# A change to a kernel

A Trainium2 kernel in raw Bass. Each change is traced through the code before it is run; then its result is given, and at the end why.

## The inputs

From the reference program:

~~~python
kernel_name = 'mk_prb_d1_jaxref_r8_66ae17'
_drawn_inputs = setup_inputs
def setup_inputs(seed: int=0):
    np.random.seed(seed)
    _w = jnp.asarray
    def _L0_attn_setup():
        import jax, jax.numpy as jnp
        import numpy as np
        HIDDEN = 256
        HEADS = 16
        HEAD_DIM = HIDDEN // HEADS
        NEG = -10000000000.0
        key = jax.random.key(seed)
        k1, k2, k3 = jax.random.split(key, 3)
        x = jax.random.normal(k1, (2, 256, HIDDEN), dtype=jnp.float32)
        w_qkv = jax.random.normal(k2, (HIDDEN, 3 * HIDDEN), dtype=jnp.float32) / np.sqrt(HIDDEN)
        w_out = jax.random.normal(k3, (HIDDEN, HIDDEN), dtype=jnp.float32) / np.sqrt(HIDDEN)
        return {'x': x, 'w_qkv': w_qkv, 'w_out': w_out}
    _L0_attn_in = _L0_attn_setup()
    def _L0_ffn_setup():
        import jax, jax.numpy as jnp
        import numpy as np
        BF16 = jnp.bfloat16
        E4M3 = jnp.float8_e4m3fn
        FEATURES = 256
        HIDDEN = 1024
        B, S = (4, 256)
        def _qdot(x, w, out_dtype=BF16):
            return jnp.dot(x.astype(E4M3), w.astype(E4M3), preferred_element_type=out_dtype)
        key = jax.random.key(seed)
        k1, k2, k3 = jax.random.split(key, 3)
        x = jax.random.normal(k1, (B, S, FEATURES), dtype=BF16)
        w_gating = jax.random.normal(k2, (2, FEATURES, HIDDEN), dtype=jnp.float32) / np.sqrt(FEATURES)
        w_linear = jax.random.normal(k3, (HIDDEN, FEATURES), dtype=jnp.float32) / np.sqrt(HIDDEN)
        return {'x': x, 'w_gating': w_gating, 'w_linear': w_linear}
    _L0_ffn_in = _L0_ffn_setup()
    _d = {'L0_attn_x': _L0_attn_in['x'], 'L0_attn_w_qkv': _L0_attn_in['w_qkv'], 'L0_attn_w_out': _L0_attn_in['w_out'], 'L0_ffn_w_gating': _L0_ffn_in['w_gating'], 'L0_ffn_w_linear': _L0_ffn_in['w_linear']}
    _x0 = _d['L0_attn_x']
    _d['L0_attn_x'] = jax.random.normal(jax.random.fold_in(jax.random.key(seed), 1), (16, 256, 256), dtype=_x0.dtype)
    del _x0
    return _d
def setup_inputs(seed=0):
    import zlib
    import numpy as np
    out = dict(_drawn_inputs(seed))
    spreads = {}
    factors = {}
    for name, (base, spread) in spreads.items():
        noise = np.random.default_rng([zlib.crc32(name.encode()), seed]).standard_normal(out[name].shape)
        drawn = base * np.exp(spread * noise) if base else spread * noise
        out[name] = jnp.asarray(drawn.astype(out[name].dtype))
    for name, factor in factors.items():
        out[name] = (out[name] * factor).astype(out[name].dtype)
    return out
~~~

## The kernel

This version passes the check below. Parts that the changes do not touch are left out, as marked.

~~~python
from contextlib import ExitStack
import concourse.bass as bass
from concourse import mybir
F32 = mybir.dt.float32
F32R = mybir.dt.float32r
BF16 = mybir.dt.bfloat16
FP8 = mybir.dt.float8e4
ALU = mybir.AluOpType
ACT = mybir.ActivationFunctionType
AXIS_X = mybir.AxisListType.X
P = 128
EPS = 1e-5
MASKED = -1e30
def attention_ffn(nc, x, w_qkv, w_out, w_gating, w_linear, out):
    B, S, D = x.shape
    H = 16
    DH = D // H
    HID = w_linear.shape[0]
    KD = D // P
    TILES = B * S // P
    CT = 4
    C = CT * P
    CHUNKS = TILES // CT
    J = HID // P
    QT = S // P
# ... lines 26 to 28 left out
    GROUPS = 4
    LAST = B - 1
# ... lines 31 to 37 left out
    xt_store = nc.dram_tensor("xt_store", (B, P, 2 * KD, S), F32, kind="Internal").ap()
    ctx = ExitStack()
    with ctx:
# ... lines 41 to 44 left out
        xres = sb("xres", [P, TILES, D], F32)
        stack = [sb(f"stack{i}", [P, PAIRS, QT, 2, P], F32R) for i in range(NB)]
        arena = sb("arena", [P, UNITS, 2, 512], F32)
        wg_raw = arena[:, :, :, :].rearrange("p n e b -> p (n e b)")[:, 0:2 * KD * HID].rearrange("p (g k n) -> p g k n", g=2, k=KD)
        wl_raw = arena[:, :, :, :].rearrange("p n e b -> p (n e b)")[:, 2 * KD * HID:2 * KD * HID + J * D].rearrange("p (j n) -> p j n", j=J)
        w_raw = sb("w_raw", [P, KD, 4 * D], F32)
        wq_part = sb("wq_part", [P, 2, KD, 4 * D], F32R)
        wg8 = sb("wg8", [P, 2, KD, HID], FP8)
        wl8 = sb("wl8", [P, J, D], FP8)
        xn = sb("xn", [P, CT, D], F32)
        xt_part = sb("xt_part", [P, 2, KD, C], F32R)
        x8 = sb("x8", [P, 2, KD, C], FP8)
        gate = sb("gate", [P, 2, C], BF16)
        act8 = sb("act8", [P, 2, J, C], FP8)
        ffn = sb("ffn", [P, 2, 2, D], BF16)
# ... lines 60 to 67 left out
        xs = [sb(f"xs{i}", [P, 2, KD, S], F32R) for i in range(2)]
        qk_part = sb("qk_part", [P, 2, QT, 4, P], F32R)
        spare = qk_part[0:2 * DH, 0, 0, :, :].bitcast(F32).rearrange("p (t a) s -> p t a s", a=2)
        v_aug = [sb(f"v_aug{i}", [P, QT, H, 2 * DH], F32) for i in range(3)]
        row_max = sb("row_max", [P, 2, 32], F32)
        max_rows = sb("max_rows", [P, 2, 32], F32)
        y = [w_raw[:, 0, i * QT * D:(i + 1) * QT * D].rearrange("p (t d) -> p t d", t=QT) for i in range(2)]
        causal = sb("causal", [P, QT, P], BF16)
# ... lines 76 to 81 left out
        ps = ctx.enter_context(nc.psum_tensor("ps", [P, 8, 512], F32))
        gate_ps, up_ps, xt_ps = [ps[:, i, :] for i in (0, 1)], [ps[:, i, :] for i in (2, 3)], [ps[:, i, :] for i in (4, 5)]
        max_ps, misc = ps[:, 3:6, :], ps[:, 6:8, :]
        down_ps = [misc[:, 0, :], misc[:, 1, :]]
        x0_in = [sem(f"x0_in{i}") for i in range(2)]
        x_in = [sem(f"x_in{i}") for i in range(CHUNKS - 1)]
# ... lines 88 to 94 left out
        xt_ready, xt_hi, x8_done, xt_lo, xt_stored = sem("xt_ready"), sem("xt_hi"), sem("x8_done"), sem("xt_lo"), sem("xt_stored")
        gate_ready, up_ready, gelu_done, act_done = sem("gate_ready"), sem("up_ready"), sem("gelu_done"), sem("act_done")
        down_ready, ffn_done, residual_done = sem("down_ready"), sem("ffn_done"), sem("residual_done")
# ... lines 98 to 100 left out
        qk_lo = [sem(f"qk_lo{i}") for i in range(2)]
# ... lines 102 to 107 left out
        exp_ready, exp_done = sem("exp_ready"), sem("exp_done")
        p_masked = [sem(f"p_masked{i}") for i in range(2)]
        pv_ready, o_by_q_done = sem("pv_ready"), sem("o_by_q_done")
        den_done, o_norm_done = sem("den_done"), sem("o_norm_done")
        ot_ready, ot_hi, ot_lo, ot_used = sem("ot_ready"), sem("ot_hi"), sem("ot_lo"), sem("ot_used")
        y_copied, y_done, y_summed = sem("y_copied"), sem("y_done"), sem("y_summed")
# ... lines 114 to 117 left out
        def qk_bank(b, u):
            return ps[:, 4 + u, :] if b == 0 else misc[:, u, :]
        def v_bank(b):
            return ps[:, 4, :] if b == 0 else misc[:, 0 if b <= 2 else 1, :]
# ... lines 122 to 127 left out
        def has(b):
            return 0 <= b < B
        def turned(b, c):
            return 2 * b + c + 1
        def pv_bank(b, c):
            if 2 * b + c == 2 * LAST + 1:
                return ps[:, 5, :]
            return misc[:, 1 if 2 * b + c >= 2 * LAST - 1 else 0, :]
        def out_bank(b):
            return ps[:, 3, :] if b == LAST else ps[:, 4, :] if b == LAST - 1 else misc[:, 0, :]
# ... lines 138 to 140 left out
        def _(sp):
            def load_x(c, n, done):
                sp.dma_start(xres[:, c * CT:(c + n) * CT, :], x_tiles[:, c * CT:(c + n) * CT, :]).then_inc(done, 16)
            for i in range(2):
                half = slice(i * CT // 2, (i + 1) * CT // 2)
                sp.dma_start(xres[:, half, :], x_tiles[:, half, :]).then_inc(x0_in[i], 16)
# ... lines 147 to 156 left out
            def store_xt(c):
                sp.wait_ge(xt_lo, KD * (c + 1))
# ... lines 159 to 163 left out
            sp.dma_start(w_raw[:, :, 0:3 * D], w_qkv.rearrange("(k p) n -> p k n", p=P)).then_inc(wq_in, 16)
            sp.dma_start(w_raw[:, :, 3 * D:4 * D], w_out.rearrange("(k p) n -> p k n", p=P)).then_inc(wq_in, 16)
            load_x(4, 1, x_in[3])
            def load_ahead(c):
                if c + 4 < CHUNKS:
# ... lines 169 to 175 left out
            for c in range(1, CHUNKS - 2):
                store_xt(c)
                load_ahead(c)
            def load_xs(b):
                if b >= 2:
                    sp.wait_ge(v_ready, b - 1)
                if b == 2:
                    sp.wait_ge(xt_stored, 16 * B)
                sp.dma_start(xs[b % 2][:, :, :, :].rearrange("p a k s -> p (a k) s").bitcast(F32),
                             xt_store[b]).then_inc(xs_in[b % 2], 16)
            def fill_stack(b, g):
                sp.wait_ge(qk_lo[g], b + 1)
                if b >= NB:
                    sp.wait_ge(exp_ready, 2 * (GROUPS * (b - NB) + 2 * (g + 1)))
# ... lines 190 to 198 left out
            def store_y(b):
                sp.wait_ge(*((y_summed, b - LAST + 3) if b >= LAST - 2 else (y_done, b + 1)))
                sp.dma_start(out_tiles[b], y[b % 2][:, :, :]).then_inc(y_stored[b % 2], 16)
            sp.wait_ge(xt_stored, 16 * (B - 4))
            load_xs(0)
            load_xs(1)
            store_xt(CHUNKS - 2)
            store_xt(CHUNKS - 1)
# ... lines 207 to 212 left out
            for s in range(B + 3):
                if has(s - 1) and s < B:
                    place_max(s - 1, 1)
                if s >= 1 and has(s + 1):
                    fill_stack(s + 1, 0)
                    fill_stack(s + 1, 1)
                if has(s):
# ... lines 220 to 222 left out
                if has(s + 3):
                    load_xs(s + 3)
                if has(s - 3):
                    store_y(s - 3)
            for i in range(2):
                sp.wait_ge(y_stored[i], 16 * (B // 2))
        @block.gpsimd
        def _(pool):
# ... lines 231 to 241 left out
            def find_rstd(c):
                pool.wait_ge(stats_done, c + 1)
                settled(pool)
                nc.gpsimd.tensor_scalar(var_eps[:], mean_var[:, :, 1], EPS, None, ALU.add).then_inc(eps_added, 1)
# ... lines 246 to 249 left out
            def normalize(c, i):
                pool.wait_ge(rstd_done, c + 1)
                pool.wait_ge(xt_ready, KD * c)
                return nc.gpsimd.tensor_scalar(xn[:, i, :], xres[:, c * CT + i, :], mean_var[:, i, 0:1], rstd[:, i:i + 1],
# ... lines 254 to 256 left out
            def add_ffn(c, i):
                pool.wait_ge(ffn_done, 2 * c + i + 1)
                t = c * CT + 2 * i
                nc.gpsimd.tensor_tensor(xres[:, t:t + 2, :], xres[:, t:t + 2, :], ffn[:, i], ALU.add).then_inc(residual_done, 1)
            def split_wq(i):
                cols = slice(i * D, (i + 1) * D)
                pool.wait_ge(wq_hi_done, i + 1)
                for k in range(KD):
                    last = nc.gpsimd.tensor_tensor(by_row(wq_part[:, 1, k, cols], i), by_head(w_raw[:, k, cols], i),
                                                   by_row(wq_part[:, 0, k, cols].bitcast(F32), i), ALU.subtract)
                last.then_inc(wq_split, 1)
            def make_masks():
# ... lines 269 to 273 left out
                for half in range(2):
                    part = above[64 * half:64 * half + 64, :]
                    last = nc.gpsimd.affine_select(part, part, pattern=[[-1, 64]], compare_op=ALU.is_ge,
                                                   fill=MASKED, base=0, channel_multiplier=1)
                    link(last)
# ... lines 279 to 282 left out
            def make_spare():
                link(nc.gpsimd.memset(spare[:, :, :, :], 0.0))
                for u in range(2):
                    for row, t, side, first, many, value in ((0, 0, 0, 0, 64, MASKED), (0, 0, 1, 64, 64, 1.0), (1, 1, 0, 0, 64, MASKED),
                                                             (1, 1, 1, 64, 64, 1.0), (DH - 1, 0, 1, 0, P, -1.0), (DH - 1, 1, 1, 0, P, -1.0)):
                        part = spare[:, t, side, first:first + many]
                        last = nc.gpsimd.affine_select(part, part, pattern=[[0, many]], compare_op=ALU.not_equal, fill=value,
                                                       base=-(DH * u + row), channel_multiplier=1)
                        if u == 0 or row < DH - 1 or t == 0:
                            link(last)
                last.then_inc(spare_made, 1)
            make_masks()
            for c in range(CHUNKS):
                if c >= 2:
                    add_ffn(c - 2, 1)
                if c + 2 < CHUNKS:
                    find_rstd(c + 2)
                if c == 0:
# ... lines 301 to 310 stand in the diff
                    split_wq(c - 2)
            add_ffn(CHUNKS - 2, 1)
            def mask(b, c, ii):
                h = GROUPS * b + 2 * c + ii
                pool.wait_ge(exp_done, 2 * h + 1)
                width = 2 * P if ii else P
# ... lines 317 to 319 left out
                pool.wait_ge(exp_done, 2 * h + 2)
# ... lines 321 to 323 left out
            def split_ot(b, c):
                pool.wait_ge(ot_hi, 2 * b + c + 1)
                nc.gpsimd.tensor_tensor(ot_part[b % 2][:, 1, c, :], ot_raw[:, c, :], ot_part[b % 2][:, 0, c, :].bitcast(F32),
                                        ALU.subtract).then_inc(ot_lo, 1)
            def add_x(b):
                pool.wait_ge(y_copied, b + 1)
                nc.gpsimd.tensor_tensor(y[b % 2][:, :, :], y[b % 2][:, :, :], xres[:, b * QT:(b + 1) * QT, :], ALU.add).then_inc(y_done, 1)
            mask(0, 0, 0)
            mask(0, 0, 1)
            mask(0, 1, 0)
# ... lines 334 to 341 stand in the diff
                    split_ot(s - 2, 0)
                    mask(s - 1, 1, 0)
                    split_ot(s - 2, 1)
                    continue
                if has(s - 3):
                    add_x(s - 3)
                mask(s - 1, 1, 0)
                split_ot(s - 2, 0)
# ... lines 350 to 360 stand in the diff
                return xres[:, bass.ds(c * CT + i, 1), :].rearrange("p a d -> p (a d)")
            def find_stats(c, i):
                if c == 0 and i % 2 == 0:
                    dve.wait_ge(x0_in[i // 2], 16)
                elif i == 0:
                    dve.wait_ge(x_in[c - 1], 16)
# ... lines 367 to 369 left out
            def aggregate(c):
                dve.wait_ge(stats_step, c + 1)
                settled(dve)
                for i in range(CT):
                    last = nc.vector.bn_aggr(mean_var[:, i, :], stats[:, i, :])
                last.then_inc(stats_done, 1)
            def normalize(c, i):
                if i == 0:
                    dve.wait_ge(rstd_done, c + 1)
                    if c != 0:
                        dve.wait_ge(xt_ready, KD * c)
# ... lines 381 to 384 left out
            def split_xt(c, k):
                dve.wait_ge(xt_hi, KD * c + k + 1)
                nc.vector.tensor_tensor(xt_part[:, 1, k, :], xt_ps[k][:], xt_part[:, 0, k, :].bitcast(F32),
                                        ALU.subtract).then_inc(xt_lo, 1)
# ... lines 389 to 391 left out
            for i in range(CT):
                find_stats(0, i)
            aggregate(0)
            for i in range(CT):
                normalize(0, i)
            dve.wait_ge(wg_in[0], 16)
# ... lines 398 to 405 stand in the diff
                                        qk_part[:, g, :, QHI:KLO, :].bitcast(F32), ALU.subtract).then_inc(qk_lo[g], 1)
            def multiply(c, j):
                dve.wait_ge(gelu_done, J * c + j + 1)
                dve.wait_ge(up_ready, J * c + j + 1)
                settled(dve)
                nc.vector.tensor_tensor(act8[:, c % 2, j, :], up_ps[j % 2][:], gate[:, j % 2, :], ALU.mult, saturate=False).then_inc(act_done, 1)
            for j in range(J):
                multiply(0, j)
                if j == 0:
                    aggregate(1)
                if j == 1:
                    dve.wait_ge(wg_in[1], 16)
# ... lines 418 to 425 stand in the diff
            aggregate(2)
            for j in range(J):
                multiply(1, j)
                if j in (0, 1):
                    split_xt(1, j)
                if j == 2:
                    for i in range(2):
                        normalize(2, i)
                if 3 <= j <= 4:
                    for i in range(2):
# ... lines 436 to 449 stand in the diff
                    if c + 2 < CHUNKS and j in (2, 3):
                        for i in range(2):
                            find_stats(c + 2, 2 * (j - 2) + i)
                    if c + 2 < CHUNKS and j == 4:
                        aggregate(c + 2)
                    if c + 1 < CHUNKS and j in (4, 6):
                        split_xt(c + 1, j // 2 - 2)
                    if c + 2 < CHUNKS and j >= 6:
# ... lines 458 to 464 stand in the diff
                heads, width = (2, 2 * P) if ii else (4, P)
                to = row_max[:, c, 0:2 * PAIRS].rearrange("p (u h t) -> p t u h", t=QT, u=2)
                nc.vector.tensor_reduce(to[:, ii, :, 4 - heads:4], max_ps[:, 0:2, :].rearrange("p e (h k) -> p e h k", k=width),
                                        axis=AXIS_X, op=ALU.max).then_inc(max_done, 1)
                dve.wait_ge(max_ready, 2 * g + 2)
                for i in range(2):
                    col = PAIRS * ii + QT * i + 1
                    last = nc.vector.tensor_tensor_reduce(
                        masked[:, i, :], max_ps[:, 2, i * 2 * P:(i + 1) * 2 * P],
                        causal[:, :, :].rearrange("p a k -> p (a k)"), 1.0, -3e38,
                        ALU.add, ALU.max, row_max[:, c, col:col + 1])
                last.then_inc(max_done, 1)
            def turn_max(b, c):
                dve.wait_ge(max_done, 2 * (GROUPS * b + 2 * (c + 1)))
# ... lines 479 to 483 left out
            def o_to_rows(b, c):
                dve.wait_ge(pv_ready, 2 * b + c + 1)
                nc.vector.transpose(o_by_q, pv_bank(b, c)).then_inc(o_by_q_done, 1)
            def normalize_o(b, c):
                done = 2 * b + c + 1
                o = o_by_q.rearrange("p (k e) -> p k e", e=2 * DH)
                dve.wait_ge(o_by_q_done, done)
                nc.vector.reciprocal(r_den[:, :], o[:, :, DH]).then_inc(den_done, 1)
                dve.wait_ge(den_done, done)
                nc.vector.tensor_tensor(o_norm[:, :].rearrange("p (k u d) -> p u k d", u=2, d=DH),
                                        o.rearrange("p (u k) e -> p u k e", u=2)[:, :, :, 0:DH],
                                        r_den[:, :].rearrange("p (u k) -> p u k", u=2).unsqueeze(3).broadcast_to([P, 2, S // 32, DH]),
                                        ALU.mult).then_inc(o_norm_done, 1)
                dve.wait_ge(o_norm_done, done)
                if b >= 1:
                    dve.wait_ge(ot_lo, done - 2)
                nc.vector.transpose(ot_raw[:, c, :], o_norm[:, :]).then_inc(ot_ready, 1)
            def round_o(b, c):
                dve.wait_ge(ot_ready, 2 * b + c + 1)
                dve.wait_ge(ot_lo, 2 * b + c)
                dve.wait_ge(ot_used, 2 * b + c - 3)
                nc.vector.tensor_copy(ot_part[b % 2][:, 0, c, :], ot_raw[:, c, :]).then_inc(ot_hi, 1)
            def split_o(b, c):
                dve.wait_ge(ot_hi, 2 * b + c + 1)
                dve.wait_ge(ot_lo, 2 * b + c)
                nc.vector.tensor_tensor(ot_part[b % 2][:, 1, c, :], ot_raw[:, c, :], ot_part[b % 2][:, 0, c, :].bitcast(F32),
                                        ALU.subtract).then_inc(ot_lo, 1)
            def sum_y(b):
                dve.wait_ge(ot_used, 2 * b + 2)
                dve.wait_ge(y_stored[b % 2], 16 * (b // 2))
# ... lines 514 to 519 stand in the diff
            find_max(0, 1, 0)
            split_qk(2, 0)
            find_max(0, 1, 1)
            turn_max(0, 1)
            find_max(1, 0, 0)
            split_qk(2, 1)
            find_max(1, 0, 1)
# ... lines 527 to 530 left out
            for s in range(2, B):
                o_to_rows(s - 2, 0)
                find_max(s, 0, 0)
                normalize_o(s - 2, 0)
                if has(s + 1):
                    split_qk(s + 1, 0)
                    split_qk(s + 1, 1)
                find_max(s, 0, 1)
                turn_max(s, 0)
                o_to_rows(s - 2, 1)
                find_max(s, 1, 0)
# ... lines 542 to 559 stand in the diff
            def cast_x(c, k):
                act.wait_ge(xt_ready, KD * c + k + 1)
                settled(act)
                nc.scalar.copy(x8[:, c % 2, k, :], xt_ps[k][:], saturate=False).then_inc(x8_done, 1)
            def round_xt(c, k):
                if c >= 1 and k == 0:
                    act.wait_ge(xt_stored, 16 * (C // S) * c)
                nc.scalar.copy(xt_part[:, 0, k, :], xt_ps[k][:]).then_inc(xt_hi, 1)
            def gelu(c, j):
                act.wait_ge(gate_ready, J * c + j + 1)
                if J * c + j >= 2:
                    act.wait_ge(act_done, J * c + j - 1)
                nc.scalar.activation(gate[:, j % 2, :], gate_ps[j % 2][:], ACT.Gelu_apprx_tanh).then_inc(gelu_done, 1)
            def copy_ffn(c, i):
# ... lines 574 to 580 stand in the diff
                cols = slice(i * D, (i + 1) * D)
                for k in range(KD):
                    last = nc.scalar.copy(by_row(wq_part[:, 0, k, cols], i), by_head(w_raw[:, k, cols], i))
                last.then_inc(wq_hi_done, 1)
            def copy_qk(b, g):
                act.wait_ge(qk_ready[g], b + 1)
                if b == 0:
                    act.wait_ge(stack_spare, 16 * NB)
                if b >= 1:
                    act.wait_ge(stacked[g], 48 * b)
                made = qk_bank(b, g).rearrange("p (a t s) -> p t a s", a=2, t=QT)
                nc.scalar.copy(qk_part[:, g, :, QHI:KLO, :], made).then_inc(qk_hi[g], 1)
            def evacuate_v(b):
# ... lines 594 to 598 left out
                nc.scalar.copy(v_aug[b % 3][:, :, :, 0:DH], v_bank(b).rearrange("p (t h d) -> p t h d", t=QT, h=H)).then_inc(v_done, 1)
            def exponent(b, c, ii):
                h = GROUPS * b + 2 * c + ii
# ... lines 602 to 604 left out
                nc.scalar.activation(arena[:, 3 * c + 2 * ii, :, :], exp_banks(b, ii)[:, 0:2, :], ACT.Exp).then_inc(exp_done, 1)
                act.wait_ge(exp_ready, 2 * h + 2)
                nc.scalar.activation(arena[:, 3 * c + 1, ii, :], exp_banks(b, ii)[:, 2, :], ACT.Exp).then_inc(exp_done, 1)
            def round_ot(b, c):
                act.wait_ge(ot_ready, 2 * b + c + 1)
                if b == 0:
                    act.wait_ge(xt_stored, 16 * B)
                else:
                    if b >= 2:
                        act.wait_ge(ot_used, 2 * b + c - 3)
                nc.scalar.copy(ot_part[b % 2][:, 0, c, :], ot_raw[:, c, :]).then_inc(ot_hi, 1)
            def copy_y(b):
                act.wait_ge(ot_used, 2 * b + 2)
                if b >= 2:
                    act.wait_ge(y_stored[b % 2], 16 * (b // 2))
                nc.scalar.copy(y[b % 2][:, :, :], out_bank(b).rearrange("p (t d) -> p t d", t=QT)).then_inc(y_copied, 1)
# ... lines 621 to 627 stand in the diff
                rows = slice(2 * i, 2 * i + 2)
                act.wait_ge(wl_in, 16)
                nc.scalar.copy(wl8[:, rows, :], wl_raw[:, rows, :], saturate=False).then_inc(wl_cast, 1)
            for j in range(J):
                gelu(0, j)
                if j == 2:
                    half = slice(HID // 2, HID)
                    act.wait_ge(wg_in[1], 16)
                    nc.scalar.copy(wg8[:, 0, :, half], wg_raw[:, 0, :, half], saturate=False).then_inc(wg_cast[1], 1)
                if j in (3, 4):
                    cast_wl(j - 3)
                if j == 5:
                    cast_x(1, 0)
                    cast_x(1, 1)
                if j >= 6:
                    cast_wl(j - 4)
# ... lines 644 to 655 stand in the diff
                        copy_ffn(c - 1, 0)
                    if 2 <= c <= 5 and j == 2:
                        round_wq(c - 2)
                    if c == CHUNKS - 1 and j in (0, 2):
# ... lines 660 to 668 stand in the diff
            evacuate_v(1)
            copy_qk(2, 0)
            copy_qk(2, 1)
            evacuate_v(2)
            exponent(0, 0, 0)
            exponent(0, 0, 1)
            exponent(0, 1, 0)
            for s in range(2, B):
                exponent(s - 2, 1, 1)
                if has(s + 1):
# ... lines 679 to 686 stand in the diff
                    evacuate_v(s + 1)
                if has(s - 3):
                    copy_y(s - 3)
                round_ot(s - 2, 0)
                exponent(s - 1, 1, 0)
                round_ot(s - 2, 1)
            exponent(LAST - 1, 1, 1)
            exponent(LAST, 0, 0)
# ... lines 695 to 700 stand in the diff
        def _(pe):
            def transpose_x(c, k):
                if k == 0:
                    pe.wait_ge(xn_done, c + 1)
                if 1 <= c <= 2 and k == 0:
                    pe.wait_ge(xn_by_pool, c)
                if c >= 1:
                    pe.wait_ge(xt_lo, KD * (c - 1) + k + 1)
                for i in range(CT):
                    last = nc.tensor.transpose(xt_ps[k][:, i * P:(i + 1) * P], xn[:, i, k * P:(k + 1) * P], ident[:])
                last.then_inc(xt_ready, 1)
            pe.wait_ge(consts, 1)
            def keep_warm(n):
                for i in range(n):
                    nc.tensor.transpose(gate_ps[1][:, 0:P], ident[:], ident[:])
# ... lines 716 to 722 stand in the diff
                if c == 0 and j == J // 2:
                    pe.wait_ge(wg_cast[1], 2)
                if j == 0:
                    pe.wait_ge(x8_done, KD * (c + 1))
                if J * c + j >= 2:
                    pe.wait_ge(gelu_done, J * c + j - 1)
                    settled(pe)
                for k in range(KD):
                    last = nc.tensor.matmul(gate_ps[j % 2][:], wg8[:, 0, k, j * P:(j + 1) * P], x8[:, c % 2, k, :],
                                            start=(k == 0), stop=(k == KD - 1))
                last.then_inc(gate_ready, 1)
                if J * c + j >= 2:
                    pe.wait_ge(act_done, J * c + j - 1)
                    settled(pe)
                for k in range(KD):
                    last = nc.tensor.matmul(up_ps[j % 2][:], wg8[:, 1, k, j * P:(j + 1) * P], x8[:, c % 2, k, :],
                                            start=(k == 0), stop=(k == KD - 1))
                last.then_inc(up_ready, 1)
            def down(c, piece):
                i, t, late = piece // 4, piece // 2 % 2, piece % 2
                if piece < 2:
                    pe.wait_ge(act_done, J * c + J // 2 * (piece + 1))
                if c == 0 and piece < 2:
                    pe.wait_ge(wl_cast, 2 * (piece + 1))
# ... lines 747 to 754 stand in the diff
            TERMS = [(a, z, kt) for a, z in ((0, 0), (0, 1), (1, 0)) for kt in range(KD)]
            def project_qk(b, u):
                if u == 0:
                    pe.wait_ge(xs_in[b % 2], 16 * (b // 2 + 1))
                for s in range(2):
                    col = s * D + u * P
                    for i, (a, z, kt) in enumerate(TERMS):
                        last = nc.tensor.matmul(qk_bank(b, u)[:, s * S:(s + 1) * S], wq_part[:, a, kt, col:col + P],
                                                xs[b % 2][:, z, kt, :], start=(i == 0), stop=(i == len(TERMS) - 1))
                last.then_inc(qk_ready[u], 1)
            def project_v(b):
                for t in range(QT):
                    for i, (a, z, kt) in enumerate(TERMS):
                        last = nc.tensor.matmul(v_bank(b)[:, t * D:(t + 1) * D], xs[b % 2][:, z, kt, t * P:(t + 1) * P],
                                                wq_part[:, a, kt, 2 * D:3 * D], start=(i == 0), stop=(i == len(TERMS) - 1))
                last.then_inc(v_ready, 1)
            for c in range(CHUNKS):
                for j in range(J):
                    gate_up(c, j)
                    if c >= 1:
                        down(c - 1, j)
                    for k in range(KD):
                        if c + 1 < CHUNKS and j == turn_places(c)[k]:
                            transpose_x(c + 1, k)
                    if c == CHUNKS - 1 and j == 0:
                        pe.wait_ge(wq_split, 4)
                        pe.wait_ge(xt_lo, KD * CHUNKS)
                        project_qk(0, 0)
                    if c == CHUNKS - 1 and j == 2:
                        project_qk(0, 1)
# ... lines 785 to 793 stand in the diff
                nc.tensor.matmul(max_ps[:, bank, :].rearrange("p (h k) -> p h k", k=width)[:, :, first:first + 64],
                                 pick[rows, i, :], above[rows, :].unsqueeze(1).broadcast_to([64, heads, 64]),
                                 start=(i == 0), stop=False, skip_group_check=True)
            def scores(maxima, exps):
                if maxima:
                    b, c, ii = maxima
                    g = GROUPS * b + 2 * c + ii
# ... lines 801 to 809 left out
                    for i in range(heads):
                        for u in range(2):
                            rows = slice(64 * u, 64 * u + ROW)
                            last = nc.tensor.matmul(max_ps[:, u, i * width:(i + 1) * width],
# ... lines 814 to 816 left out
                    last.then_inc(max_ready, 1)
                if exps:
                    eb, ec, ei = exps
                    h = GROUPS * eb + 2 * ec + ei
# ... lines 821 to 823 left out
                    if eb == LAST and ei == 0:
                        pe.wait_ge(*((max_done, 2 * GROUPS * B) if ec == 0 else (exp_done, 2 * h - 3)))
                    elif h >= 1:
                        pe.wait_ge(exp_done, 2 * h - (3 if eb == LAST else 1))
                    heads, width, kt = (2, 2 * P, 0) if ei else (4, P, 1)
                    for i in range(heads):
                        for u in range(2):
                            rows = slice(64 * u, 64 * u + ROW + 1)
                            last = nc.tensor.matmul(exp_banks(eb, ei)[:, u, i * width:(i + 1) * width],
                                                    est[rows, 4 * ec + 4 - heads + i, kt, 1, :],
                                                    est[rows, 4 * ec + 4 - heads + i, kt:QT, 0, :],
                                                    start=True, stop=True)
                    last.then_inc(exp_ready, 1)
                if maxima and g >= 1:
                    pe.wait_ge(max_done, 2 * g)
                if exps and eb == LAST:
                    pe.wait_ge(exp_done, 2 * h - 2)
                elif exps and h >= 1:
                    pe.wait_ge(exp_done, 2 * h)
# ... lines 843 to 856 left out
            def times_v(b, c):
                va = v_aug[b % 3]
                pe.wait_ge(p_masked[c], GROUPS * (b + 1))
                if c == 0:
                    pe.wait_ge(v_done, b + 1)
                for u in range(2):
                    for kt in range(QT):
                        for i in range(HG):
                            if kt == 0:
                                cols = arena[:, 3 * c + 1 + i // 2, u, i % 2 * S:(i % 2 + 1) * S]
                            else:
                                cols = arena[:, 3 * c, u, i * P:(i + 1) * P]
                            last = nc.tensor.matmul(pv_bank(b, c)[32 * i:32 * i + 32, u * S + kt * P:(u + 1) * S],
                                                    va[:, kt, 2 * (HG * c + i) + u, :], cols,
                                                    start=(kt == 0), stop=(kt == QT - 1), tile_position=(0, 32 * i),
                                                    skip_group_check=True)
                last.then_inc(pv_ready, 1)
            def project_out(b, c):
                pe.wait_ge(ot_lo, 2 * b + c + 1)
                for t in range(QT):
                    for i, (a, z) in enumerate(((0, 0), (0, 1), (1, 0))):
                        last = nc.tensor.matmul(out_bank(b)[:, t * D:(t + 1) * D], ot_part[b % 2][:, z, c, t * P:(t + 1) * P],
                                                wq_part[:, a, c, 3 * D:4 * D], start=(c == t == i == 0), stop=(c == 1 and i == 2),
                                                skip_group_check=True)
                last.then_inc(ot_used, 1)
            def project_last(c):
                for z, waits in ((0, ot_hi), (1, ot_lo)):
                    pe.wait_ge(waits, 2 * LAST + c + 1)
                    for t in range(QT):
                        for a in range(2 - z):
                            last = nc.tensor.matmul(out_bank(LAST)[:, t * D:(t + 1) * D], ot_part[LAST % 2][:, z, c, t * P:(t + 1) * P],
# ... lines 888 to 893 stand in the diff
            pe.wait_ge(qk_lo[1], 1)
            scores((0, 0, 0), None)
            pe.wait_ge(ffn_done, 2 * (CHUNKS - 1))
            project_qk(1, 1)
            scores((0, 0, 1), None)
            pe.wait_ge(qk_lo[0], 2)
# ... lines 900 to 902 left out
            project_qk(2, 0)
            scores((0, 1, 1), None)
            pe.wait_ge(qk_lo[1], 2)
            project_qk(2, 1)
            scores((1, 0, 0), None)
            pe.wait_ge(qk_lo[0], 3)
            project_v(2)
            scores((1, 0, 1), (0, 0, 0))
            pe.wait_ge(qk_lo[1], 3)
            for i in range(6):
                nc.tensor.transpose(misc[:, 1, 0:P], ident[:], ident[:])
# ... lines 914 to 916 left out
            times_v(0, 0)
            for s in range(2, B):
                scores((s, 0, 0), (s - 2, 1, 1))
                if has(s + 1):
                    pe.wait_ge(o_by_q_done, turned(s - 2, 0))
                    project_qk(s + 1, 0)
                    pe.wait_ge(v_done, s + 1)
                    project_qk(s + 1, 1)
# ... lines 925 to 934 stand in the diff
                    pe.wait_ge(qk_lo[1], s + 2)
                    project_v(s + 1)
                if has(s - 3):
                    pe.wait_ge(o_by_q_done, turned(s - 2, 1))
                    for c in range(2):
                        project_out(s - 3, c)
                scores((s, 1, 1), (s - 1, 1, 0))
                pe.wait_ge(*((y_copied, s - 2) if s >= 3 else (o_by_q_done, turned(s - 2, 1))))
                times_v(s - 1, 0)
            scores(None, (LAST - 1, 1, 1))
            scores(None, (LAST, 0, 0))
            scores(None, (LAST, 0, 1))
            pe.wait_ge(v_done, B)
# ... lines 948 to 959 stand in the diff
                project_last(c)
_INS = ["L0_attn_x", "L0_attn_w_qkv", "L0_attn_w_out", "L0_ffn_w_gating", "L0_ffn_w_linear"]
_OUTS = [((16, 256, 256), "float32")]
def kernel(**inputs):
    import numpy as _np
    import concourse.bacc as _bacc
# ... lines 966 to 980 left out
~~~

## The check

Each version is built for the chip and then run in the instruction-level simulator with its race detector on. The run must end, and the outputs must be finite and agree with the reference within bounds. A version can fail by a data race, a semaphore race, a deadlock, NaN or inf, wrong values, a read of memory that it has not written, or a refusal by the build. The simulator fills memory that was never written with NaN and refuses most reads of bytes that still belong to an earlier tile.

## Change 1, to the kernel above

~~~diff
--- before.py
+++ after.py
@@ -301,10 +301,9 @@
                     normalize(2, 2)
                     normalize(2, 3).then_inc(xn_by_pool, 1)
                 if c == 1:
-                    make_spare()
-                if c == 1:
                     pool.wait_ge(wq_in, 32)
                     nc.gpsimd.tensor_scalar(w_raw[:, :, 0:D], w_raw[:, :, 0:D], Q_SCALE, None, ALU.mult).then_inc(wq_scaled, 1)
+                    make_spare()
                 if c >= 1:
                     add_ffn(c - 1, 0)
                 if 2 <= c <= 5:
@@ -334,8 +333,7 @@
             for s in range(2, B):
                 mask(s - 2, 1, 1)
                 if s == LAST:
-                    for i in range(2):
-                        add_ffn(CHUNKS - 1, i)
+                    add_ffn(CHUNKS - 1, 0)
                 mask(s - 1, 0, 0)
                 mask(s - 1, 0, 1)
                 if s == LAST:
@@ -350,11 +348,12 @@
                 split_ot(s - 2, 1)
             mask(LAST - 1, 1, 1)
             mask(LAST, 0, 0)
-            add_x(LAST - 3)
             mask(LAST, 0, 1)
             mask(LAST, 1, 0)
             mask(LAST, 1, 1)
+            split_ot(LAST - 1, 1)
             split_ot(LAST, 0)
+            add_ffn(CHUNKS - 1, 1)
         @block.vector
         def _(dve):
             def tile(c, i):
@@ -398,8 +397,11 @@
             for i in range(2):
                 part = slice(i * HID // 4, (i + 1) * HID // 4)
                 nc.vector.tensor_copy(wg8[:, :, :, part], wg_raw[:, :, :, part], saturate=False).then_inc(wg_cast[0], 1)
+            dve.wait_ge(xt_ready, 2)
+            nc.vector.tensor_copy(x8[:, 0, 1, :], xt_ps[1][:], saturate=False).then_inc(x8_done, 1)
             for i in range(CT):
                 find_stats(1, i)
+            split_xt(0, 0)
             def split_qk(b, g):
                 dve.wait_ge(qk_hi[g], b + 1)
                 nc.vector.tensor_tensor(qk_part[:, g, :, QLO:KLO + 1:3, :], qk_bank(b, g).rearrange("p (a t s) -> p t a s", a=2, t=QT),
@@ -418,8 +420,9 @@
                     half = slice(HID // 2, HID)
                     nc.vector.tensor_copy(wg8[:, 1, :, half], wg_raw[:, 1, :, half], saturate=False).then_inc(wg_cast[1], 1)
                 if j in (2, 3):
-                    split_xt(0, j - 2)
                     normalize(1, j - 2)
+                if j == 3:
+                    split_xt(0, 1)
                 if j >= J - 2:
                     for i in range(2):
                         find_stats(2, 2 * (j - J + 2) + i)
@@ -436,14 +439,13 @@
                         find_stats(3, 2 * (j - 3) + i)
                 if j == 5:
                     aggregate(3)
-                if j == 6:
-                    split_xt(2, 0)
                 if j == 7:
                     normalize(3, 0)
-            split_xt(2, 1)
             for c in range(2, CHUNKS):
                 for j in range(J):
                     multiply(c, j)
+                    if c == 2 and j < KD:
+                        split_xt(2, j)
                     if c + 1 < CHUNKS and j <= 1:
                         for i in (((1, 2), (3,)) if c == 2 else ((2,), (3,)))[j]:
                             normalize(c + 1, i)
@@ -458,7 +460,6 @@
                         normalize(c + 2, j - 6)
                     if c == CHUNKS - 1 and j in (1, 3):
                         split_qk(0, j // 2)
-            split_qk(1, 0)
             def find_max(b, c, ii):
                 g = GROUPS * b + 2 * c + ii
                 dve.wait_ge(max_ready, 2 * g + 1)
@@ -514,6 +515,7 @@
                 nc.vector.tensor_tensor(y[b % 2][:, :, :], out_bank(b).rearrange("p (t d) -> p t d", t=QT),
                                         xres[:, b * QT:(b + 1) * QT, :], ALU.add).then_inc(y_summed, 1)
             find_max(0, 0, 0)
+            split_qk(1, 0)
             split_qk(1, 1)
             find_max(0, 0, 1)
             turn_max(0, 0)
@@ -542,18 +544,24 @@
                 normalize_o(s - 2, 1)
                 find_max(s, 1, 1)
                 turn_max(s, 1)
-            for c in range(2):
-                o_to_rows(LAST - 1, c)
-                normalize_o(LAST - 1, c)
-                round_o(LAST - 1, c)
-                split_o(LAST - 1, c)
+            o_to_rows(LAST - 1, 0)
+            normalize_o(LAST - 1, 0)
+            round_o(LAST - 1, 0)
+            split_o(LAST - 1, 0)
+            dve.wait_ge(y_done, LAST - 3)
+            dve.wait_ge(y_copied, LAST - 2)
+            nc.vector.tensor_tensor(y[(LAST - 3) % 2][:, :, :], y[(LAST - 3) % 2][:, :, :],
+                                    xres[:, (LAST - 3) * QT:(LAST - 2) * QT, :], ALU.add).then_inc(y_done, 1)
+            o_to_rows(LAST - 1, 1)
+            normalize_o(LAST - 1, 1)
             o_to_rows(LAST, 0)
             normalize_o(LAST, 0)
-            sum_y(LAST - 2)
             o_to_rows(LAST, 1)
             normalize_o(LAST, 1)
+            sum_y(LAST - 2)
             split_o(LAST, 1)
             sum_y(LAST - 1)
+            dve.wait_ge(residual_done, 2 * CHUNKS)
             sum_y(LAST)
         @block.scalar
         def _(act):
@@ -574,7 +582,7 @@
                 act.wait_ge(down_ready, 2 * c + i + 1)
                 if c >= 1:
                     act.wait_ge(residual_done, 2 * c + i - 1)
-                nc.scalar.copy(ffn[:, i], down_ps[i].rearrange("p (t d) -> p t d", t=2)).then_inc(ffn_done, 1)
+                nc.scalar.copy(ffn[:, i], (misc[:, 0, :] if c == CHUNKS - 1 else down_ps[i]).rearrange("p (t d) -> p t d", t=2)).then_inc(ffn_done, 1)
             def round_wq(i):
                 if i == 0:
                     act.wait_ge(wq_scaled, 1)
@@ -621,7 +629,6 @@
             act.wait_ge(consts, 1)
             nc.scalar.activation(gate[:, 1, 0:4], ident[:, 0:4], ACT.Gelu_apprx_tanh)
             cast_x(0, 0)
-            cast_x(0, 1)
             round_xt(0, 0)
             round_xt(0, 1)
             def cast_wl(i):
@@ -644,12 +651,13 @@
             for c in range(1, CHUNKS):
                 for j in range(J):
                     gelu(c, j)
-                    if c == 1 and j < KD:
-                        round_xt(1, j)
+                    if c <= 2 and j < KD:
+                        round_xt(c, j)
                     if c + 1 < CHUNKS and j - 1 in turn_places(c):
                         k = turn_places(c).index(j - 1)
                         cast_x(c + 1, k)
-                        round_xt(c + 1, k)
+                        if c >= 2:
+                            round_xt(c + 1, k)
                     if c >= 2 and j == 0:
                         copy_ffn(c - 2, 1)
                     if j == 4:
@@ -660,9 +668,8 @@
                         copy_qk(0, j // 2)
                     if c == CHUNKS - 1 and j == 4:
                         evacuate_v(0)
-                    if c == CHUNKS - 1 and j == 6:
-                        copy_qk(1, 0)
             copy_ffn(CHUNKS - 2, 1)
+            copy_qk(1, 0)
             copy_qk(1, 1)
             act.wait_ge(act_done, J * CHUNKS)
             nc.scalar.activation(gate[:, 1, 0:4], ident[:, 0:4], ACT.Exp)
@@ -679,8 +686,7 @@
                     copy_qk(s + 1, 0)
                     copy_qk(s + 1, 1)
                 else:
-                    for i in range(2):
-                        copy_ffn(CHUNKS - 1, i)
+                    copy_ffn(CHUNKS - 1, 0)
                 exponent(s - 1, 0, 0)
                 exponent(s - 1, 0, 1)
                 if has(s + 1):
@@ -695,6 +701,8 @@
             exponent(LAST, 0, 1)
             exponent(LAST, 1, 0)
             exponent(LAST, 1, 1)
+            copy_ffn(CHUNKS - 1, 1)
+            round_ot(LAST - 1, 1)
             round_ot(LAST, 0)
             round_ot(LAST, 1)
         @block.tensor
@@ -716,7 +724,7 @@
             keep_warm(WARM_UP)
             transpose_x(0, 0)
             transpose_x(0, 1)
-            keep_warm(12)
+            keep_warm(6)
             def gate_up(c, j):
                 if c == 0 and j in (0, 2):
                     pe.wait_ge(wg_cast[0], j // 2 + 1)
@@ -747,8 +755,9 @@
                 if c >= 1 and piece % 4 == 0:
                     pe.wait_ge(ffn_done, 2 * (c - 1) + i + 1)
                 tok = (2 * i + t) * P
+                bank = misc[:, 0, :] if c == CHUNKS - 1 else down_ps[i]
                 for j in range(J // 2 * late, J // 2 * (late + 1)):
-                    last = nc.tensor.matmul(down_ps[i][:, t * D:(t + 1) * D], act8[:, c % 2, j, tok:tok + P], wl8[:, j, :],
+                    last = nc.tensor.matmul(bank[:, t * D:(t + 1) * D], act8[:, c % 2, j, tok:tok + P], wl8[:, j, :],
                                             start=(j == 0), stop=(j == J - 1))
                 if piece % 4 == 3:
                     last.then_inc(down_ready, 1)
@@ -785,9 +794,6 @@
                     if c == CHUNKS - 1 and j == 4:
                         pe.wait_ge(qk_lo[0], 1)
                         project_v(0)
-                    if c == CHUNKS - 1 and j == 6:
-                        pe.wait_ge(ffn_done, 2 * (CHUNKS - 2) + 1)
-                        project_qk(1, 0)
             def put_mask(bank, rows, heads, i):
                 width = 512 // heads
                 first = width - P + 64 * i
@@ -888,6 +894,8 @@
                                                     wq_part[:, a, c, 3 * D:4 * D], start=(c == t == z == a == 0), stop=(c == z == 1),
                                                     skip_group_check=True)
                 last.then_inc(ot_used, 1)
+            pe.wait_ge(ffn_done, 2 * (CHUNKS - 2) + 1)
+            project_qk(1, 0)
             pe.wait_ge(act_done, J * CHUNKS)
             pe.wait_ge(spare_made, 1)
             pe.wait_ge(v_done, 1)
@@ -925,10 +933,10 @@
                 else:
                     pe.wait_ge(v_done, B)
                     pe.wait_ge(o_by_q_done, turned(s - 2, 0))
-                    for piece in range(J):
+                    for piece in range(J // 2):
                         down(CHUNKS - 1, piece)
                 scores((s, 0, 1), (s - 1, 0, 0))
-                pe.wait_ge(*((qk_lo[0], s + 2) if has(s + 1) else (ffn_done, 2 * CHUNKS)))
+                pe.wait_ge(*((qk_lo[0], s + 2) if has(s + 1) else (ffn_done, 2 * CHUNKS - 1)))
                 times_v(s - 2, 1)
                 scores((s, 1, 0), (s - 1, 0, 1))
                 if has(s + 1):
@@ -948,12 +956,16 @@
             times_v(LAST - 1, 1)
             scores(None, (LAST, 1, 0))
             scores(None, (LAST, 1, 1))
+            pe.wait_ge(o_by_q_done, turned(LAST - 1, 0))
+            for piece in range(J // 2, J):
+                down(CHUNKS - 1, piece)
             pe.wait_ge(o_by_q_done, turned(LAST - 1, 1))
             times_v(LAST, 0)
+            pe.wait_ge(exp_done, 2 * (GROUPS * B - 1))
+            times_v(LAST, 1)
+            pe.wait_ge(ffn_done, 2 * CHUNKS)
             for c in range(2):
                 project_out(LAST - 2, c)
-            pe.wait_ge(exp_done, 2 * (GROUPS * B - 1))
-            times_v(LAST, 1)
             for c in range(2):
                 project_out(LAST - 1, c)
             for c in range(2):
~~~

### Trace

1. The diff, hunk by hunk.
   - Pool: `make_spare()` moves behind the Q scaling.
   - Pool: `add_ffn(7, 1)` moves to the tail, `add_x(12)` goes, and `split_ot(14, 1)` is new (`ffn_done`, `residual_done`, `y_done`, `ot_lo`).
   - DVE start: it casts `xt_ps[1]` (bank 5) into `x8[:, 0, 1, :]` with `x8_done`, and `split_xt(0, 0)` moves earlier.
   - DVE: `split_xt(0, 1)`, `split_xt(2, *)` and `split_qk(1, 0)` move later.
   - DVE tail: the y(12) addition is written out, `round_o`/`split_o(14, 1)` go, `sum_y` calls are reordered, and a `residual_done` wait is added.
   - ACT: `copy_ffn` of chunk 7 reads `misc[:, 0, :]`, and `cast_x(0, 1)` is removed.
   - ACT: `round_xt(2, *)` moves to c = 2, `copy_qk(1, 0)` moves later, chunk 7's second copy and `round_ot(14, 1)` go to the tail.
   - PE: fewer warm transposes, `down` of chunk 7 uses bank 6 only, its second half moves to the tail, `project_qk(1, 0)` moves past the loop, and `times_v(15, 1)` goes ahead of `project_out(13)`.

2. Constants: D=256, KD=2, TILES=32, CHUNKS=8, J=8, QT=2, GROUPS=4, LAST=15. `ps` banks 4 and 5 are `xt_ps[0]` and `xt_ps[1]`; banks 6 and 7 are `misc`.

3. `make_spare` writes `spare`, a view of `qk_part`. ACT's `copy_qk(0, g)` waits on `stack_spare`, and PE waits `spare_made` before scores. The filling DMA lines are left out. The block keeps its own `.then_inc(spare_made, 1)` and only becomes later, so nothing here changes which count is met.

4. The new DVE cast: `dve.wait_ge(xt_ready, 2)`, then a read of bank 5 and an increment of `x8_done`. PE's `gate_up(0, 0)` waits `x8_done` 2, met by exactly ACT's `cast_x(0, 0)` and this one. The next increment, `cast_x(1, 0)`, comes after `gelu(0, 5)`, which needs that gate to have run. The fp8 output is in SBUF, so the operand is legal. Counts are sound.

5. Does removing `cast_x(0, 1)` take a wait with it? Its body began `act.wait_ge(xt_ready, KD * c + k + 1)`, for (0, 1) a wait for 2. The ACT order now is `cast_x(0, 0)` (waits `xt_ready` 1), `round_xt(0, 0)`, `round_xt(0, 1)`. The whole of `round_xt` is printed: its only wait is `if c >= 1 and k == 0: act.wait_ge(xt_stored, ...)`, which does not apply at c = 0. The copy then reads `xt_ps[k][:]`, here all 512 columns of bank 5.

6. Who writes bank 5? PE runs `transpose_x(0, 0)`, whose last transpose raises `xt_ready` to 1, then `transpose_x(0, 1)`, four transposes into `xt_ps[1]`, raising it to 2. ACT has seen only 1. `settled(act)` sits within `cast_x(0, 0)`, ahead of its copy; its body is left out, but the call precedes both rounds and takes no k. The earlier ACT waits on `consts` precede even that. So PE's writes of bank 5 and ACT's read of it have no edge between them.

7. Could an indirect edge exist? DVE's wait for 2 orders only DVE. `xt_hi` runs from ACT to DVE, the wrong way. PE waits for nothing of `round_xt(0, 0)` before `transpose_x(0, 1)`. Two ACT copies of 512 columns may give PE time to finish, but elapsed time orders nothing. The race stands on every schedule as a missing edge.

8. A second fault in the same place: ACT's `round_xt(0, 1)` and DVE's new cast both read bank 5, on all partitions. DVE awaits `wg_in` and `xt_ready` 2, ACT awaits neither, and neither engine waits for the other. The Trainium skill's "PSUM — Partial Sum Buffer" counts two engines reading one bank and quadrant at once as a collision. `split_xt(0, 0)` waits `xt_hi` 1 only, and reads bank 4 after ACT's two reads of it, so that one is ordered.

9. The other round moves: `round_xt(1, j)` runs after both `cast_x(1, *)` at c = 0, j = 5. `round_xt(2, j)` at c = 2 follows both casts of chunk 2 in c = 1, so `xt_ready` 6 has been seen. DVE's `split_xt(2, j)` waits `xt_hi` 5 and 6, and `transpose_x(3, k)` waits `xt_lo` 5 and 6. For c ≥ 3 each round still follows its own cast. Only the (0, 1) pair lost its guard.

10. `split_xt(0, 1)` comes after DVE's own cast of bank 5, so `transpose_x(1, 1)`, waiting `xt_lo` 2, is behind every chunk 0 reader. `copy_qk(1, 0)` waits `qk_ready[0]` 2, from `project_qk(1, 0)`, now after the chunk loop and behind `ffn_done` 15-1=14+1-... this count needs care: `2 * (CHUNKS - 2) + 1` is 13, given by `copy_ffn(6, 0)`, the last user of bank 6. ACT reaches that without the moved copy.

11. Tail, bank 6: `times_v(14, 0)` writes it, `o_to_rows(14, 0)` gives `o_by_q_done` 29, and PE waits 29 before pieces 4 to 7. `copy_ffn(7, 1)` reads it and gives `ffn_done` 16, awaited before `project_out(13)`. Pieces 0 to 3 are read by `copy_ffn(7, 0)`, count 15, awaited before `times_v(13, 1)`. Every reuse has its edge.

12. Tail counts for `ot_hi`: DVE gives 29, ACT gives 30, 31, 32. For `ot_lo`: DVE 29, pool 30 and 31, DVE 32. ACT's 30 needs `ot_ready` 30, issued by DVE after its 29s. `normalize_o(15, 0)` waits `ot_lo` 29 and `normalize_o(15, 1)` waits 30. `round_ot(15, 0)` needs `ot_used` 27, from `project_out(13, 0)`, which needs only `ffn_done` 16 and `ot_lo` 27. No cycle appears.

13. y(12): DVE waits `y_done` 12 (pool's b = 0 to 11) and `y_copied` 13, then gives 13, which `store_y(12)` awaits. `sum_y(14)` needs tiles 28 and 29; `ot_lo` 30 comes from pool after `add_ffn(7, 0)`. `sum_y(15)` waits `residual_done` 16. These close.

14. Weighing: the tail is consistent. The first fault met is at the very start: `round_xt(0, 1)` reads bank 5 having seen only `xt_ready` 1 while PE may be writing it. The ACT and DVE reads of that bank add a possible collision. Stale or unwritten data could follow from the same gap, but the missing order is certain whereas the bad bytes depend on timing. The forecast is a data race report.

Verdict before the run: it fails with a data race (chance of passing: 4 in 100).

### Result

The version failed with a data race.

~~~text
PsumBankConflict: PSUM bank conflict (core 0): Activation READ(ps) and the earlier PE WRITE(ps) both use PSUM bank 5, partitions 0-31, and nothing orders them: the earlier instruction is PE instruction #38 and engine Activation is only synchronized with PE instructions through #34.
Prior Instruction I-3151 :  PE Matmult out=[dt.float32@ps_set+2944:[[4096, 128], [1, 128]]] in=[dt.float32@ident_set:[[128, 128], [1, 128]], dt.float32@xn_set+896:[[1024, 128], [1, 128]]] start_tensor_calc=True stop_tensor_calc=True is_transpose=True tile_size=(128, 128) tile_position=(0, 0)  update:S[xt_ready]++1
Current Instruction I-2231 : ACT TensorCopy out=[dt.float32r@xt_part_set+512:[[2048, 128], [1, 512]]] in=[dt.float32@ps_set+2560:[[4096, 128], [1, 512]]]  update:S[xt_hi]++1
Prior Instruction Traceback:
  File
~~~

## Trying a fix

Steps 6 and 8. PE #38, at `ps` offset 2944, is the fourth transpose of `transpose_x(0, 1)`; ACT I-2231 at 2560 is `round_xt(0, 1)`, synchronized only through #34. A wait for `x8_done` 2 there orders ACT behind both PE's writes and DVE's bank 5 read.

~~~diff
--- before.py
+++ after.py
@@ -631,4 +631,5 @@
             cast_x(0, 0)
             round_xt(0, 0)
+            act.wait_ge(x8_done, 2)
             round_xt(0, 1)
             def cast_wl(i):
~~~

Count 2 needs both ACT's `cast_x(0, 0)` and DVE's cast, which itself waited for `xt_ready` 2, so both edges arrive together. `cast_x(1, 0)` raises the third count after the wait. DVE's cast needs no `xt_hi`, and `gelu(0, 0)` already depends on count 2, so no cycle shows. The remaining risk is a hidden fault in the long tail or in the left-out lines around `spare_made`; the printed counts there close. Chance of passing: 83 in 100.

The patched version passed the check.

The run confirms that the added wait orders ACT's read of bank 5, and that no second fault shows in this build; it was not run on a chip. The patch cures the fault. DVE's part of count 2 follows its own wait for `xt_ready` 2, so one line gives both edges. It gives up the overlap of `round_xt(0, 1)` with DVE's cast, which two readers of one bank may not have anyway.

## Why change 1 failed

The Trainium skill's PSUM page decides the case: two engines on one bank and quadrant need an order, reads against reads included. Before the change the wait inside `cast_x(0, 1)` stood ahead of both rounds, and DVE did not cast from that bank.

A chip is exposed too: the skill says that the hardware does not arbitrate, so an overlap raises `PSUM_COLLISION` and a colliding read mostly returns wrong data. Whether the timing overlaps is not run.

The trace in hindsight. The forecast was right. Steps 5 and 6 decided it: the wait for 2 left with `cast_x(0, 1)`.

In step 10 the sum "15-1=14+1-..." is broken, but its count is right: `project_qk(1, 0)` uses `qk_bank(1, 0)`, bank 6, and with CHUNKS = 8 `2 * (CHUNKS - 2) + 1` is 13, given by `copy_ffn(6, 0)`, the last user of bank 6 before it.

Step 12's "needs only" is too narrow. PE runs `times_v(15, 1)` ahead of `project_out(13, 0)`, so that also stands behind `exp_done` 126 and `p_masked[1]` 64. ACT's `exponent` calls and Pool's `mask` calls for them come before the tail copies and `split_ot(14, 1)`, so the step's finding of no cycle holds.

Step 8's second fault, ACT and DVE reading bank 5 unordered, was real by the code, though no run reported it; the patched version closes it with `act.wait_ge(x8_done, 2)`. Steps 3 and 6 touched left-out lines: the stack filling and `settled`.

To carry over. When a cast or copy moves to another engine, list the waits inside the removed call and check whether a later call on the old engine relied on them, then order the two engines' reads of a shared PSUM bank as well, where they touch the same quadrant.
